# A change to a kernel

A Trainium2 kernel in raw Bass. Each change is traced through the code before it is run; then its result is given, and at the end why.

## The inputs

The reference program's inputs, by name, type and shape:

~~~text
x: float32 [8, 256, 288]
cond_1152: float32 [8, 288]
L0_cond_w_qkv: float32 [288, 864]
L0_cond_b_qkv: float32 [864]
L0_cond_w_proj: float32 [288, 288]
L0_cond_b_proj: float32 [288]
L0_cond_w_fc1: float32 [288, 1152]
L0_cond_b_fc1: float32 [1152]
L0_cond_w_fc2: float32 [1152, 288]
L0_cond_b_fc2: float32 [288]
L0_cond_w_ada: float32 [288, 1728]
L0_cond_b_ada: float32 [1728]
L1_cond_P: float32 [288, 64]
L1_cond_W: float32 [2016, 288]
L1_cond_b: float32 [2016]
~~~

## The kernel

This version passes the check below. Parts that the changes do not touch are left out, as marked.

~~~python
from contextlib import ExitStack
import numpy as np
import concourse.bass as bass
from concourse import mybir
B, N, D = 8, 256, 288
H = 16
HD = D // H
HID = 4 * D
R = 64
P128 = 128
KB, KP = 3, 96
NT = N // P128
FT = HID // P128
HG, GH = 4, 4
# ... lines 15 to 17 left out
PER_SAMPLE_SQ = 3
SQUARINGS = (B - 1) * PER_SAMPLE_SQ
QR_STEPS = R // B
LN_EPS = 1e-6
KIND = {"shift_a": 0, "scale_a": 1, "gate_a": 2, "shift_f": 3, "scale_f": 4, "gate_f": 5}
MOD = ["shift_a", "scale_a", "shift_f", "scale_f"]
WCHUNK = 4
CHUNKS = R // WCHUNK
Q4 = B // 2
def at_least(engine, semaphore, value):
    if isinstance(value, int) and value <= 0:
        return
    engine.wait_ge(semaphore, value)
# ... lines 31 to 33 left out
def build(nc, t):
# ... lines 35 to 37 left out
    with ctx:
        def sb(name, shape, dt=f32, where=ctx):
            return where.enter_context(nc.sbuf_tensor(name, shape, dt))
        def sem(name):
            return ctx.enter_context(nc.semaphore(name))
        ident = sb("ident", [P128, P128])
        sel = sb("sel", [P128, P128])
        wqkv_hi, wqkv_lo = sb("wqkv_hi", [KP, KB, 3 * D], f32r), sb("wqkv_lo", [KP, KB, 3 * D], f32r)
        wfc1_hi, wfc1_lo = sb("wfc1_hi", [KP, KB, HID], f32r), sb("wfc1_lo", [KP, KB, HID], f32r)
        wfc2_hi, wfc2_lo = sb("wfc2_hi", [P128, FT, D], f32r), sb("wfc2_lo", [P128, FT, D], f32r)
        wproj = sb("wproj", [P128, HG, D])
        bqk = sb("bqk", [P128, 6])
        bv = sb("bv", [P128, D])
        bfc1 = sb("bfc1", [P128, FT])
        bfc2 = sb("bfc2", [P128, D])
        mod = sb("mod", [KP, len(MOD) * KB, B])
# ... lines 54 to 60 stand in the diff
        striu = sb("striu", [R, R])
# ... lines 62 to 67 stand in the diff
            .rearrange("p (q k) -> p q k", q=Q4)
        rowmask = sb("rowmask", [KP, KB, R + 1])
        Pm = sb("Pm", [KP, KB, R + 1])
# ... lines 71 to 75 left out
        gates = sb("gates", [B, 2 * D])
        wada = sb("wada", [KP, KB, 6 * D], f32, setup_ctx)
        raw_qkv = sb("raw_qkv", [KP, KB, 3 * D], f32, setup_ctx)
        raw_fc1 = sb("raw_fc1", [KP, KB, HID], f32, setup_ctx)
        raw_fc2 = sb("raw_fc2", [P128, FT, D], f32, setup_ctx)
# ... lines 81 to 85 left out
        o_nrm = sb("o_nrm", [P128, HG, N])
        skew_ctx = ExitStack()
        wskew = sb("wskew", [KP, 3, KB, WCHUNK, R], f32, skew_ctx)
# ... lines 89 to 92 left out
        xa = sb("xa", [P128, NT, D])
        xb = sb("xb", [P128, NT, D])
# ... lines 95 to 98 left out
        h32 = sb("h32", [KP, KB, N])
        h1_hi, h1_lo = sb("h1_hi", [KP, KB, N], f32r), sb("h1_lo", [KP, KB, N], f32r)
        h2_hi, h2_lo = sb("h2_hi", [KP, KB, N], f32r), sb("h2_lo", [KP, KB, N], f32r)
# ... lines 102 to 108 stand in the diff
        gb2 = sb("gb2", [P128, D])
        gated = sb("gated", [P128, 2, D])
        rot_out = probs[0:R, 0:3, :, :, :].rearrange("p a b c n -> p (a b c n)")[:, 0:B * D]\
# ... lines 112 to 118 left out
        x3T = (h32[:], g32[0:KP])
        z_sb = (gated[0:R, 0, 0:N], gated[0:R, 1, 0:N])
        x_fin = (xa, xb)
# ... lines 122 to 141 stand in the diff
        def _(sp):
# ... lines 143 to 174 stand in the diff
            sp.wait_ge(S["gates_stored"], 16)
            load(gate_bc[:], gate_dram[0, :].partition_broadcast(P128), S["gate_in"])
            sp.wait_ge(S["ones_set"], 1)
            sp.wait_ge(S["setup_done"], 1)
# ... lines 179 to 195 left out
            def next_xa(n):
                sp.wait_ge(S["xn1"], n * NT)
                sp.dma_start(xa[:], t["x"][n]).then_inc(S["xa_in"], 16)
            def x3_to_scratch(n):
                sp.wait_ge(S["x3_out"], (n + 1) * NT)
                sp.dma_start(x3_dram[n], xb[:]).then_inc(S["x3_stored"], 16)
            def next_xb(n):
                sp.dma_start(gate_bc[:], gate_dram[bass.ds(n, 1), :].rearrange("o d -> (o d)")
                             .partition_broadcast(P128)).then_inc(S["gate_in"], 16)
                sp.wait_ge(S["x3_stored"], n * 16)
# ... lines 206 to 213 stand in the diff
                if not last_attention:
                    next_xa(i + 2)
                negmax(i + 1)
                x3_to_scratch(i)
                next_xb(i + 1)
# ... lines 219 to 240 left out
        def _(pe):
            def mm(out, lhsT, rhs, start, stop):
                return pe.matmul(out, lhsT, rhs, start=start, stop=stop)
            def mm3(out, lhsT, rhs, start, stop):
# ... lines 245 to 264 stand in the diff
                for f in range(2):
                    last = mm(out(slice(f * R, (f + 1) * R)), lhsT(slice(f * R, (f + 1) * R)),
                              rhs(slice(f * R, (f + 1) * R)), True, True)
# ... lines 268 to 281 stand in the diff
                                  lambda p: rhs[p, q, :])
                return last
            def turned(bk, src):
                for q in range(Q4):
                    last = halves(lambda p: bank[p, bk, q * R:(q + 1) * R], lambda p: src[p, q, :],
                                  lambda p: ident[p, p])
# ... lines 288 to 294 stand in the diff
                    if k == 1:
                        last = halves(lambda p: bank[p, 0, 0:Q4 * R], lambda p: ones[p, :],
                                      lambda p: X[p].rearrange("p b j -> p (b j)"))
                    elif k < EXP_ROUNDS - 1:
# ... lines 299 to 301 left out
                last.then_inc(S["exp_pe"], 1)
            def square(s):
                by_register(pe, S["exp_out"], s + EXP_ROUNDS, S["passed_pe"])
                per_sample(6, 0, XT, X)
                per_sample(6, Q4 * R, X, XT).then_inc(S["exp_pe"], 1)
            def qr(n, k, bk, o):
                pe.wait_ge(S["pivot_out"], n * QR_STEPS + (k + 1))
                for kb in range(KB):
                    mm(bank[0:KP, bk, o:o + R], pivot[:, kb:kb + 1].to_broadcast([KP, KP]), Pm[:, kb, 0:R],
                       kb == 0, kb == KB - 1)
                mm(bank[0:KP, bk, o + R:o + 2 * R], pivot[:, KB:KB + 1].to_broadcast([KP, KP]), Pm[:, 0, 0:R],
                   True, True).then_inc(S["dots_pe"], 1)
# ... lines 314 to 351 left out
            def qk(n, i):
# ... lines 353 to 363 left out
            def v(n):
                for tt in range(NT):
                    for kb in range(KB):
                        last = mm3(bank[:, tt, 0:D], (h1_hi[:, kb, tt * P128:(tt + 1) * P128],
                                                      h1_lo[:, kb, tt * P128:(tt + 1) * P128]),
                                   (wqkv_hi[:, kb, 2 * D:3 * D], wqkv_lo[:, kb, 2 * D:3 * D]), kb == 0, kb == KB - 1)
                    last.then_inc(S["v_pe"], 1)
            def max_scores(n, h):
# ... lines 372 to 381 left out
            def max_transpose(n):
                pe.wait_ge(S["max_out"], (n + 1) * H)
                pe.wait_ge(S["sr_out"], n * QR_STEPS + 5)
                for tt in range(NT):
                    last = pe.transpose(bank[0:H, 7, tt * P128:(tt + 1) * P128], rowmax[:, tt, :], ident[:])
                last.then_inc(S["maxt_pe"], 1)
            def scores(n, i):
                if i == 0:
                    pe.wait_ge(S["nm_in"], (n + 1) * 32)
                    pe.wait_ge(S["ones_in"], 16)
                if i >= 2:
                    pe.wait_ge(S["prob_out"], n * 8 + i - 1)
# ... lines 394 to 397 left out
                last.then_inc(S["st_pe"], 1)
            def pv(n, g):
                pe.wait_ge(S["prob_out"], n * 8 + 2 * g + 2)
# ... lines 401 to 408 stand in the diff
                        last = mm(bank[32 * j:32 * j + 32, 6 + g % 2, 0:N], v_aug[:, tt, h, :],
# ... lines 410 to 417 stand in the diff
                    for g in range(HG):
                        last = mm(bank[:, tt, 0:D], o_nrm[:, g, tt * P128:(tt + 1) * P128], wproj[:, g, :],
                                  g == 0, g == HG - 1)
                    last.then_inc(S["proj_pe"], 1)
# ... lines 422 to 424 left out
            def fc1(n, j):
                if j == 0:
                    pe.wait_ge(S["h2_out"], (n + 1) * KB)
                if j >= 2:
                    pe.wait_ge(S["gelu_out"], n * FT + j - 1)
# ... lines 430 to 434 left out
            def fc2(n, k):
                pe.wait_ge(S["glo_out"], n * FT + k + 1)
                for tt in range(NT):
                    last = mm3(bank[:, tt, 0:D], (g_hi[:, k % NG, tt * P128:(tt + 1) * P128],
# ... lines 439 to 549 stand in the diff
            pe.wait_ge(S["x2_out"], (n + 1) * NT)
            for j in range(1, FT):
                fc1(n, j)
# ... lines 553 to 579 left out
        def _(act):
            def split(raw, hi, arrived, done):
                act.wait_ge(S[arrived], 16)
                act.activation(hi[:], raw[:], ACT.Copy).then_inc(S[done], 1)
            def h1(n):
                for kb in range(KB):
                    act.wait_ge(S["h32_1"], n * KB + (kb + 1))
                    act.activation(h1_hi[:, kb, :], h32[:, kb, :], ACT.Copy).then_inc(S["hhi1"], 1)
            def qk(n):
# ... lines 589 to 594 left out
            def h2(n):
                for kb in range(KB):
                    act.wait_ge(S["h32_2"], n * KB + kb + 1)
                    act.activation(h2_hi[:, kb, :], h32[:, kb, :], ACT.Copy).then_inc(S["hhi2"], 1)
# ... lines 599 to 604 left out
            def o_copy(n, g):
                act.wait_ge(S["pv_pe"], n * HG + g + 1)
                at_least(act, S["nrm_out"], n * HG + g - 1 if g >= 1 else n * HG)
                act.activation(o_raw[:, g % 2, :], bank[:, 6 + g % 2, 0:N], ACT.Copy).then_inc(S["o_out"], 1)
            def attention(n, last_attention):
                for i in range(4):
                    exp(n, i)
                o_copy(n, 0)
                exp(n, 4)
                exp(n, 5)
# ... lines 615 to 623 stand in the diff
                    act.wait_ge(S["fc1_pe"], n * FT + j + 1)
                    if j >= NG:
                        act.wait_ge(S["fc2k_pe"], n * FT + j - 2)
                    act.activation(g32[:, j % NG, :], bank[:, 2 + j % 2, 0:N], ACT.Gelu_apprx_tanh,
                                   bias=bfc1[:, j:j + 1]).then_inc(S["gelu_out"], 1)
                    act.wait_ge(S["gelu_out"], n * FT + j + 1)
                    act.activation(g_hi[:, j % NG, :], g32[:, j % NG, :], ACT.Copy).then_inc(S["ghi_out"], 1)
            def step(i, last_attention):
                qk(i + 1)
                h2(i)
                gelu(i)
                attention(i + 1, last_attention)
            act.wait_ge(S["cond_in"], 16)
# ... lines 637 to 646 stand in the diff
            step(B - 2, True)
            h2(B - 1)
            gelu(B - 1)
            with act.Fori(0, B // 2) as i:
                for u in range(2):
                    act.wait_ge(S["t3_pe"], i * 2 + (u + 1))
                    act.activation(x3T[u][:, 2, :], bank[0:KP, 2 * u + 1, 0:N], ACT.Copy).then_inc(S["x3t_rest"], 1)
                for u in range(2):
                    act.wait_ge(S["z_pe"], i * 2 + (u + 1))
                    act.activation(z_sb[u], bank[0:R, 2 * u + 1, N:2 * N], ACT.Copy).then_inc(S["z_out"], 1)
        @block.gpsimd
        def _(pool):
            def rstd_of(w, n, mv_sem, eps_sem, out_sem):
                by_register(pool, mv_sem, (n + 1) * NT, S["passed_pool"])
# ... lines 661 to 664 left out
            def root(n, k):
                pool.wait_ge(S["sr_out"], n * QR_STEPS + (k + 1))
                pool.tensor_tensor(small[:, 0:1], sr[:, bass.ds(n * QR_STEPS + k, 1)], power[0:KP, 1:2],
                                   ALU.pow).then_inc(S["root_out"], 1)
            def x2_bias(n):
                pool.wait_ge(S["gate_in"], (n + 1) * 16)
                pool.tensor_tensor(gb2[:], gate_bc[:, D:2 * D], bfc2[:], ALU.mult).then_inc(S["gb2_out"], 1)
                pool.wait_ge(S["gb2_out"], n + 1)
                pool.wait_ge(S["xn2"], (n + 1) * NT)
                pool.tensor_tensor(xb[:], xb[:], gb2[:].unsqueeze(1).to_broadcast([P128, NT, D]),
                                   ALU.add).then_inc(S["x2b_out"], 1)
            def g_low(n, j):
# ... lines 677 to 706 stand in the diff
            pool.memset(power[:, 0:1], -0.5)
            pool.memset(power[:, 1:2], 0.5).then_inc(S["pool_set"], 1)
            pool.wait_ge(S["pool_set"], 1)
# ... lines 710 to 721 left out
        def _(dve):
            links = [0]
            def link(ins):
                links[0] += 1
                ins.then_inc(S["link"], 1)
                dve.wait_ge(S["link"], links[0])
            def split_low(raw, hi, lo, done, out):
                dve.wait_ge(S[done], 1)
                dve.tensor_tensor(lo[:], raw[:], hi[:].bitcast(f32), ALU.subtract).then_inc(S[out], 1)
# ... lines 731 to 742 stand in the diff
                    link(dve.tensor_tensor(As[:], XT[:], matrices(0), ALU.subtract))
                    last = dve.scalar_tensor_tensor(X[:], As[:], -1.0, As[:], ALU.mult, ALU.max)
                elif k == 1:
# ... lines 746 to 761 left out
            def square(s):
# ... lines 763 to 778 left out
            QR_1, QR_7 = bank[0:KP, 1, 384:384 + 2 * R], bank[0:KP, 7, 0:2 * R]
            def qr_first(n, k, where):
                dve.wait_ge(S["dots_pe"], n * QR_STEPS + (k + 1))
                dve.tensor_copy(sr[:], where).then_inc(S["sr_out"], 1)
                dve.wait_ge(S["sr_out"], n * QR_STEPS + (k + 1))
                qlink(n, k, 1, dve.tensor_scalar(hs, sr[:, bass.ds(n * QR_STEPS + (k + R), 1)], 0.0, 0.5, ALU.is_ge,
                                                 ALU.subtract))
            def qr_second(n, k):
# ... lines 787 to 843 left out
                    by_register(dve, stat_sem, n * NT + tt + 1, S["passed"])
                    dve.bn_aggr(mv[:, w, tt, :], stats[:, tt, :]).then_inc(mv_sem, 1)
            def norm_apply(n, w, x, rstd_sem, out_sem):
                dve.wait_ge(rstd_sem, n + 1)
                for tt in range(NT):
                    dve.tensor_scalar(xn[:, tt, :], x[:, tt, :], mv[:, w, tt, 0:1], rstd[:, w, tt:tt + 1],
                                      ALU.subtract, ALU.mult).then_inc(out_sem, 1)
# ... lines 851 to 855 left out
            def h1(n):
                dve.wait_ge(S["t1_pe"], n + 1)
                for kb in range(KB):
                    h32_of(n, kb, 0, 0, S["h32_1"])
            def h1_low(n):
                for kb in range(KB):
                    dve.wait_ge(S["hhi1"], n * KB + kb + 1)
                    dve.tensor_tensor(h1_lo[:, kb, :], h32[:, kb, :], h1_hi[:, kb, :].bitcast(f32),
                                      ALU.subtract).then_inc(S["h1_out"], 1)
            def h2(n):
# ... lines 866 to 871 stand in the diff
                                      ALU.subtract).then_inc(S["h2_out"], 1)
            def qk_low(n, i):
                nh = HEADS[i // 2]
                dve.wait_ge(S["qk_hi_out"], n * 6 + i + 1)
                dve.scalar_tensor_tensor(qk_lo[0:nh * HD, i, :], bank[0:nh * HD, 2 + i % 4, 0:N],
                                         bqk[0:nh * HD, i:i + 1], qk_hi[0:nh * HD, i, :].bitcast(f32),
                                         ALU.add, ALU.subtract).then_inc(S["qk_lo_out"], 1)
            def v_out(n):
                for tt in range(NT):
                    dve.wait_ge(S["v_pe"], n * NT + tt + 1)
                    dve.tensor_tensor(v_aug[:, tt, :, 0:HD], bank[:, tt, 0:D].rearrange("p (h d) -> p h d", d=HD),
                                      bv[:].rearrange("p (h d) -> p h d", d=HD), ALU.add).then_inc(S["v_out"], 1)
            def row_max(n, h):
                dve.wait_ge(S["max_pe"], n * H + h + 1)
                dve.tensor_reduce(rowmax[:, :, h], bank[:, 4 + h % 2, :].rearrange("p (t m) -> p t m", t=NT),
                                  AX.X, ALU.max).then_inc(S["max_out"], 1)
            def neg_max(n):
                dve.wait_ge(S["maxt_pe"], n + 1)
                at_least(dve, S["nm_in"], n * 32)
                dve.tensor_scalar(nm_hi[:], bank[0:H, 7, 0:N], -1.0, None, ALU.mult).then_inc(S["nmhi_out"], 1)
                dve.wait_ge(S["nmhi_out"], n + 1)
# ... lines 893 to 900 stand in the diff
                for tt in range(NT):
                    dve.wait_ge(S["proj_pe"], n * NT + tt + 1)
                    dve.tensor_tensor(gated[:, tt, :], bank[:, tt, 0:D], gate_bc[:, 0:D], ALU.mult).then_inc(S["gated1"], 1)
                for tt in range(NT):
                    dve.wait_ge(S["gated1"], n * NT + tt + 1)
                    dve.tensor_tensor(xb[:, tt, :], xb[:, tt, :], gated[:, tt, :], ALU.add).then_inc(S["x2_out"], 1)
            def x3(n):
                dve.wait_ge(S["fc2k_pe"], (n + 1) * FT)
                dve.wait_ge(S["x2b_out"], n + 1)
                for tt in range(NT):
                    dve.tensor_tensor(gated[:, tt, :], bank[:, tt, 0:D], gate_bc[:, D:2 * D], ALU.mult).then_inc(S["gated2"], 1)
# ... lines 912 to 1019 stand in the diff
                    dve.wait_ge(S["t3_pe"], i * 2 + (u + 1))
                    dve.tensor_copy(x3T[u][:, 0:2, :].rearrange("p a n -> p (a n)"),
                                    bank[0:KP, 2 * u, :]).then_inc(S["x3t_out"], 1)
                for u in range(2):
                    for tt in range(NT):
                        dve.wait_ge(S["rot_pe"], i * 4 + (2 * u + tt + 1))
                        dve.tensor_tensor(x_fin[u][:, tt, :], x_fin[u][:, tt, :], bank[:, 4 + 2 * u + tt, 0:D],
                                          ALU.add).then_inc(S["y_out"], 1)
def layouts(a):
# ... lines 1029 to 1041 left out
    for qk in range(2):
# ... lines 1043 to 1048 left out
    b_qk = np.zeros((P128, 6), f)
# ... lines 1050 to 1055 left out
    w_proj = np.zeros((HG, GH, 32, D), f)
    w_proj[:, :, :HD] = np.asarray(a["L0_cond_w_proj"]).reshape(HG, GH, HD, D)
    w_proj[0, 0, HD] = np.asarray(a["L0_cond_b_proj"])
# ... lines 1059 to 1064 left out
    iu, ju = np.triu_indices(R, k=1)
    w = np.zeros((D, R, R), f)
    w[:, ju, iu] = np.asarray(a["L1_cond_W"]).T
# ... lines 1068 to 1074 stand in the diff
        sel[m // 32 * 32 + HD, m] = 1
    o["sel"] = sel
    o["striu"] = np.triu(np.ones((R, R), f), 1)
    o["eye2"] = np.concatenate([np.eye(R, dtype=f), np.eye(R, dtype=f)])
    o["rowmask"] = blocks(np.tril(np.ones((D, R + 1), f)))
    o["thr"] = np.tile((2.0 ** np.arange(SQUARINGS)).astype(f), (P128, 1))
# ... lines 1081 to 1092 left out
~~~

## The check

Each version is built for the chip and then run in the instruction-level simulator with its race detector on. The run must end, and the outputs must be finite and agree with the reference within bounds. A version can fail by a data race, a semaphore race, a deadlock, NaN or inf, wrong values, a read of memory that it has not written, or a refusal by the build. The simulator fills memory that was never written with NaN and refuses most reads of bytes that still belong to an earlier tile.

## Change 1, to the kernel above

~~~diff
--- before.py
+++ after.py
@@ -54,7 +54,7 @@
         scond = sb("scond", [KP, KB, B])
         ones_r = sb("ones_r", [2, N], f32r)
         power = sb("power", [P128, 2])
-        bskew = sb("bskew", [P128, R])
+        bskew = sb("bskew", [P128, R // 2])
         thr = sb("thr", [P128, SQUARINGS])
         ones = sb("ones", [P128, R])
         eye2 = sb("eye2", [P128, R])
@@ -62,6 +62,7 @@
         bada = sb("bada", [KP, len(MOD) * KB])
         As, X, XT = (sb(n, [P128, Q4, R]) for n in ("As", "X", "XT"))
         keep = sb("keep", [P128, Q4, R], i32)
+        X_flat = X[:].rearrange("p q j -> p (q j)")
         norm1, scl = sb("norm1", [P128, Q4]), sb("scl", [P128, Q4])
         fi = sb("fi", [P128, SQUARINGS, Q4], i32)
         flags = keep[:].bitcast(f32).rearrange("p q r -> p (q r)")[:, 0:Q4 * SQUARINGS]\
@@ -102,7 +103,7 @@
         NS = 6
         qk_hi, qk_lo = sb("qk_hi", [6 * HD, NS, N], f32r), sb("qk_lo", [6 * HD, NS, N], f32r)
         o_raw = sb("o_raw", [P128, 2, N])
-        o_inv = sb("o_inv", [P128, 2, N])
+        o_inv = sb("o_inv", [P128, 2, NT, GH])
         rowmax = sb("rowmax", [P128, NT, H])
         nm_hi, nm_lo = sb("nm_hi", [H, N], f32r), sb("nm_lo", [H, N], f32r)
         gate_bc = sb("gate_bc", [P128, 2 * D])
@@ -122,20 +123,20 @@
         bank = ctx.enter_context(nc.psum_tensor("bank", [P128, 8, 512], f32))
         gate_dram = nc.dram_tensor("gate_scratch", (B, 2 * D), f32).ap()
         x3_dram = nc.dram_tensor("x3_scratch", (B, P128, NT, D), f32).ap()
-        names = """consts wada_in cond_in bias_in p_in qkv_in fc1_in fc2_in
-        silu ada_pe gates_pe ada_out gates_out gates_stored hi_qkv hi_fc1 hi_fc2 lo_qkv split_out ones_set ones_in pool_set
-        link setup_done skew_pe skew_out exp_pe exp_out exp_small keep_out passed passed_pe passed_pool
+        names = """consts ident_in wada_in wada_rest cond_in bias_in p_in qkv_in fc1_in fc2_in
+        silu ada_pe gates_pe ada_out gates_out gates_stored hi_qkv hi_fc1 hi_fc2 lo_qkv split_out adab_pe adab_out ones_set ones_in pool_set
+        link setup_done skew_pe skew_sum perm_pe skew_out exp_pe exp_out exp_small keep_out passed passed_pe passed_pool
         pivot_out dots_pe sr_out root_out qr_link refl_out fac_pe fac_out
         xa_in xb_in x3_stored gate_in
         stat1 stat2 mv1 mv2 eps1 eps2 rstd1 rstd2 xn1 xn2 t1_pe t2_pe h32_1 h32_2 hhi1 hhi2 h1_out h2_out
         qk_pe qk_hi_out qk_lo_out v_pe v_out max_pe max_out maxt_pe nmhi_out nm_out nm_in
-        st_pe prob_out pv_pe o_out bc_pe inv_out nrm_out proj_pe gated1 x2_out
+        st_pe prob_out pv_pe o_out sums_pe inv_out bc_pe nrm_out proj_pe gated1 x2_out
         gb2_out x2b_out fc1_pe gelu_out ghi_out glo_out fc2k_pe gated2 x3_out
         fin_in0 fin_in1 t3_pe x3t_out x3t_rest z_pe z_out rot_pe y_out y_stored"""
         S = {n: sem(n) for n in names.split()}
         stack_in = [sem(f"stack_in{i}") for i in range(6)]
         wskew_in = [sem(f"wskew_in{i}") for i in range(3)]
-        N_CONSTS = 8
+        N_CONSTS = 7
         EXP_ROUNDS = TAYLOR + 2
         block = ctx.enter_context(nc.Block())
         @block.sync
@@ -143,32 +144,35 @@
             def load(dst, src, s):
                 sp.dma_start(dst, src).then_inc(s, 16)
             load(scond[:], t["condT"], S["cond_in"])
-            load(wada[:], t["w_ada"], S["wada_in"])
+            load(wada[:, :, 0:2 * D], t["w_ada"][:, :, 0:2 * D], S["wada_in"])
             load(bada[:], t["b_ada"], S["wada_in"])
-            load(gates[:], t["b_gate"], S["wada_in"])
             load(xa[:], t["x"][0], S["xa_in"])
-            load(ident[:], t["ident"], S["consts"])
+            load(ident[:], t["ident"], S["ident_in"])
             load(raw_qkv[:], t["w_qkv"], S["qkv_in"])
-            load(sel[:], t["sel"], S["consts"])
+            load(wada[:, :, 2 * D:6 * D], t["w_ada"][:, :, 2 * D:6 * D], S["wada_rest"])
+            load(gates[:], t["b_gate"], S["wada_rest"])
+            load(raw_fc1[:], t["w_fc1"], S["fc1_in"])
+            load(bqk[:], t["b_qk"], S["bias_in"])
+            load(raw_fc2[:], t["w_fc2"], S["fc2_in"])
+            load(Pm[:], t["P"], S["consts"])
             load(rowmask[:], t["rowmask"], S["consts"])
-            load(thr[:], t["thr"], S["consts"])
-            load(bskew[:], t["b_skew"], S["consts"])
-            load(Pm[:], t["P"], S["consts"])
-            load(eye2[:], t["eye2"], S["consts"])
-            load(striu[:], t["striu"], S["consts"])
-            load(bqk[:], t["b_qk"], S["bias_in"])
-            load(bv[:], t["b_v"].partition_broadcast(P128), S["bias_in"])
-            load(raw_fc1[:], t["w_fc1"], S["fc1_in"])
-            load(raw_fc2[:], t["w_fc2"], S["fc2_in"])
-            load(bfc1[:], t["b_fc1"], S["bias_in"])
-            load(bfc2[:], t["b_fc2"].partition_broadcast(P128), S["bias_in"])
-            load(wproj[:], t["w_proj"], S["bias_in"])
-            load(xb[:], t["x"][0], S["xb_in"])
             def skew_load(c):
                 if c >= 3:
                     sp.wait_ge(S["skew_pe"], c - 2)
                 load(wskew[:, c % 3], t["w_skew"][:, :, c * WCHUNK:(c + 1) * WCHUNK, :], wskew_in[c % 3])
             for c in range(3):
+                skew_load(c)
+            load(sel[:], t["sel"], S["consts"])
+            load(thr[:], t["thr"], S["consts"])
+            load(bskew[:], t["b_skew"], S["consts"])
+            load(eye2[:], t["eye2"], S["consts"])
+            load(striu[:], t["striu"], S["consts"])
+            load(bv[:], t["b_v"].partition_broadcast(P128), S["bias_in"])
+            load(bfc1[:], t["b_fc1"], S["bias_in"])
+            load(bfc2[:], t["b_fc2"].partition_broadcast(P128), S["bias_in"])
+            load(wproj[:], t["w_proj"], S["bias_in"])
+            load(xb[:], t["x"][0], S["xb_in"])
+            for c in range(3, CHUNKS):
                 skew_load(c)
             sp.wait_ge(S["gates_out"], 1)
             load(gate_dram, gates[:], S["gates_stored"])
@@ -206,8 +210,6 @@
                 sp.dma_start(xb[:], t["x"][n]).then_inc(S["xb_in"], 16)
             stack(0)
             next_xa(1)
-            for c in range(3, CHUNKS):
-                skew_load(c)
             negmax(0)
             def step(i, last_attention):
                 stack(i + 1)
@@ -245,20 +247,19 @@
                 mm(out, lhsT[0], rhs[0], start, False)
                 mm(out, lhsT[0], rhs[1], False, False)
                 return mm(out, lhsT[1], rhs[0], False, stop)
-            def ada():
-                pe.wait_ge(S["silu"], 1)
-                pe.wait_ge(S["wada_in"], 48)
-                for m, name in enumerate(MOD):
+            def ada(m0, done):
+                for m in range(m0, m0 + 2):
                     for fb in range(KB):
-                        c = KIND[name] * D + fb * KP
+                        c = KIND[MOD[m]] * D + fb * KP
                         o = (m * KB + fb) * B
                         for kb in range(KB):
-                            last = mm(bank[0:KP, 2, o:o + B], wada[:, kb, c:c + KP], scond[:, kb, :],
+                            last = mm(bank[0:KP, 2 + m0 // 2, o:o + B], wada[:, kb, c:c + KP], scond[:, kb, :],
                                       kb == 0, kb == KB - 1)
-                last.then_inc(S["ada_pe"], 1)
+                last.then_inc(S[done], 1)
+            def gate_rows():
                 for g, name in enumerate(("gate_a", "gate_f")):
                     for kb in range(KB):
-                        last = mm(bank[0:B, 3 + g, 0:D], scond[:, kb, :],
+                        last = mm(bank[0:B, 4 + g, 0:D], scond[:, kb, :],
                                   wada[:, kb, KIND[name] * D:(KIND[name] + 1) * D], kb == 0, kb == KB - 1)
                 last.then_inc(S["gates_pe"], 1)
             def halves(out, lhsT, rhs):
@@ -268,14 +269,21 @@
                 return last
             def skew(c):
                 pe.wait_ge(wskew_in[c % 3], 16 * (c // 3 + 1))
-                at_least(pe, S["skew_out"], c - 1)
-                for jj in range(WCHUNK):
+                for jj in range(0, WCHUNK, 2):
                     for kb in range(KB):
-                        for f in range(2):
-                            last = mm(bank[f * R:(f + 1) * R, 6 + c % 2, jj:Q4 * WCHUNK:WCHUNK],
-                                      wskew[:, c % 3, kb, jj, :], scond[:, kb, f * Q4:(f + 1) * Q4],
-                                      kb == 0, kb == KB - 1)
+                        pair = (c * WCHUNK + jj) // 2
+                        last = mm(bank[:, 6, pair:B * R // 2:R // 2],
+                                  wskew[:, c % 3, kb, jj:jj + 2, :].rearrange("p j i -> p (j i)"), scond[:, kb, :],
+                                  kb == 0, kb == KB - 1)
                 last.then_inc(S["skew_pe"], 1)
+            def skew_place():
+                pe.wait_ge(S["skew_sum"], 1)
+                for odd in range(2):
+                    for f in range(2):
+                        half = slice(odd * R, (odd + 1) * R)
+                        last = mm(bank[f * R:(f + 1) * R, 7, odd:Q4 * R:2], ident[half, half],
+                                  X_flat[half, f * Q4 * R // 2:(f + 1) * Q4 * R // 2], True, True)
+                last.then_inc(S["perm_pe"], 1)
             def per_sample(bk, o, lhsT, rhs):
                 for q in range(Q4):
                     last = halves(lambda p: bank[p, bk, o + q * R:o + (q + 1) * R], lambda p: lhsT[p, q, :],
@@ -288,7 +296,7 @@
                 return last
             def exp_round(k):
                 if k == 0:
-                    pe.wait_ge(S["skew_out"], CHUNKS)
+                    pe.wait_ge(S["skew_out"], 1)
                     last = turned(0, XT)
                 else:
                     pe.wait_ge(S["exp_out"], k)
@@ -401,8 +409,10 @@
                 if g == 0:
                     pe.wait_ge(S["v_out"], (n + 1) * NT)
                     pe.wait_ge(S["nm_out"], n + 1)
+                if g == 1:
+                    pe.wait_ge(S["sr_out"], n * QR_STEPS + 6)
                 if g >= 2:
-                    pe.wait_ge(S["inv_out"], n * HG + g - 1)
+                    pe.wait_ge(S["nrm_out"], n * HG + g - 1)
                 for tt in range(NT):
                     for j in range(GH):
                         h = GH * g + j
@@ -410,8 +420,18 @@
                                   probs[:, h // 2 % 4, h % 2, tt, :], tt == 0, tt == NT - 1)
                 last.then_inc(S["pv_pe"], 1)
             def sums(n, g):
-                pe.wait_ge(S["o_out"], n * HG + g + 1)
-                mm(bank[:, 6 + g % 2, N:2 * N], sel[:], o_raw[:, g % 2, :], True, True).then_inc(S["bc_pe"], 1)
+                pe.wait_ge(S["o_out"], n * HG + (g + 1))
+                for tt in range(NT):
+                    last = mm(bank[:, 6 + g % 2, N + tt * GH:N + (tt + 1) * GH],
+                              o_raw[:, g % 2, tt * P128:(tt + 1) * P128], sel[:, 0:P128:32], True, True)
+                last.then_inc(S["sums_pe"], 1)
+            def spread(n, g):
+                pe.wait_ge(S["inv_out"], n * HG + (g + 1))
+                for tt in range(NT):
+                    for j in range(GH):
+                        last = mm(bank[32 * j:32 * j + 32, 6 + g % 2, N + tt * P128:N + (tt + 1) * P128],
+                                  o_inv[:, g % 2, tt, j:j + 1].to_broadcast([P128, 32]), ident[:], True, True)
+                last.then_inc(S["bc_pe"], 1)
             def proj(n):
                 pe.wait_ge(S["nrm_out"], (n + 1) * HG)
                 for tt in range(NT):
@@ -439,111 +459,106 @@
                                                   g_lo[:, k % NG, tt * P128:(tt + 1) * P128]),
                                (wfc2_hi[:, k, :], wfc2_lo[:, k, :]), k == 0, k == FT - 1)
                 last.then_inc(S["fc2k_pe"], 1)
-            def attention(n, first, last_attention):
-                def exp_of_first(*rounds):
-                    for k in rounds if first else ():
-                        exp_round(k)
+            def attention(n, last_attention):
                 scores(n, 0)
                 scores(n, 1)
-                exp_of_first(0)
-                if not first:
-                    pe.wait_ge(S["x3_out"], n * NT)
-                qr(n, 5, 1, 384)
+                qr(n, 5, 7, 0)
                 scores(n, 2)
-                exp_of_first(1)
                 scores(n, 3)
-                exp_of_first(2)
                 pv(n, 0)
-                exp_of_first(3)
                 scores(n, 4)
-                exp_of_first(4)
                 scores(n, 5)
-                exp_of_first(5)
+                sums(n, 0)
+                at_least(pe, S["x3_out"], n * NT)
+                qr(n, 6, 1, 384)
                 pv(n, 1)
-                exp_of_first(6)
-                sums(n, 0)
-                qr(n, 6, 1, 384)
-                exp_of_first(7)
+                spread(n, 0)
                 scores(n, 6)
                 if not last_attention:
-                    if first:
-                        pe.wait_ge(S["exp_out"], 8)
                     pe.wait_ge(S["sr_out"], n * QR_STEPS + 7)
                     t1(n + 1)
                 scores(n, 7)
-                if first:
-                    pe.wait_ge(S["h32_1"], 2 * KB)
-                exp_of_first(8, 9)
+                sums(n, 1)
                 pv(n, 2)
-                exp_of_first(10)
-                sums(n, 1)
+                spread(n, 1)
                 if not last_attention:
                     pe.wait_ge(S["h32_1"], (n + 2) * KB)
                 qr(n, 7, 1, 384)
-                exp_of_first(11)
+                sums(n, 2)
                 pv(n, 3)
-                sums(n, 2)
+                spread(n, 2)
                 sums(n, 3)
+            MAX_HEADS = [(), (0, 1), (2, 3), (4, 5), (6, 7), (8, 9), (10, 11, 12), (13, 14, 15), ()]
             def step(i, last_attention):
                 n = i + 1
-                pe.wait_ge(S["inv_out"], n * HG)
+                qk(n, 0)
+                spread(i, 3)
+                qk(n, 1)
+                pe.wait_ge(S["sr_out"], n * QR_STEPS)
                 proj(i)
                 qr(n, 0, 7, 0)
-                for k in range(3):
-                    qk(n, k)
-                qr(n, 1, 7, 0)
-                for k in range(3, 6):
+                for k in range(2, 6):
                     qk(n, k)
                 pe.wait_ge(S["qk_lo_out"], n * 6 + 4)
                 t2(i)
+                qr(n, 1, 7, 0)
                 pe.wait_ge(S["x2_out"], (i + 1) * NT)
                 v(n)
-                qr(n, 2, 7, 0)
                 pe.wait_ge(S["qk_lo_out"], n * 6 + 6)
                 fc1(i, 0)
                 for j in range(1, FT):
                     fc1(i, j)
                     if j == 2:
                         pe.wait_ge(S["v_out"], (n + 1) * NT)
+                    if j == FT - 1:
+                        max_transpose(n)
                     if j >= 2:
                         fc2(i, j - 2)
-                    max_scores(n, 2 * j - 2)
-                    max_scores(n, 2 * j - 1)
-                    if j in (2, 4):
+                    for h in MAX_HEADS[j]:
+                        max_scores(n, h)
+                    if j in (1, 3, 5):
                         qr(n, 2 + j // 2, 7, 0)
-                    if j in (1, 3, 5):
-                        square(i * PER_SAMPLE_SQ + j // 2)
-                max_transpose(n)
+                    if j in (2, 4, 6):
+                        square(i * PER_SAMPLE_SQ + (j // 2 - 1))
                 fc2(i, FT - 2)
                 fc2(i, FT - 1)
-                attention(n, False, last_attention)
-            ada()
-            pe.wait_ge(S["consts"], 16 * N_CONSTS)
+                attention(n, last_attention)
+            pe.wait_ge(S["silu"], 1)
+            pe.wait_ge(S["wada_in"], 32)
+            ada(0, "ada_pe")
+            pe.wait_ge(S["ident_in"], 16)
             t1(0)
+            pe.wait_ge(S["wada_rest"], 32)
+            ada(2, "adab_pe")
+            gate_rows()
             pe.wait_ge(S["lo_qkv"], 1)
             pe.wait_ge(S["gates_out"], 1)
             for k in range(6):
                 qk(0, k)
-            v(0)
-            pe.wait_ge(S["pool_set"], 1)
-            pe.wait_ge(S["v_out"], NT)
             for c in range(CHUNKS):
                 skew(c)
-                if c == 0:
-                    pe.wait_ge(S["qk_lo_out"], 6)
-                max_scores(0, c)
-                if c % 3 == 2:
-                    qr(0, c // 3, 1, 384)
-            pe.wait_ge(S["skew_out"], CHUNKS)
+                if c % 4 == 2:
+                    qr(0, c // 4, 1, 384)
+            pe.wait_ge(S["sr_out"], 4)
+            v(0)
+            skew_place()
+            pe.wait_ge(S["pool_set"], 1)
+            pe.wait_ge(S["consts"], 16 * N_CONSTS)
+            pe.wait_ge(S["v_out"], NT)
+            qr(0, 4, 1, 384)
+            for h in range(H):
+                if h < EXP_ROUNDS:
+                    exp_round(h)
+                max_scores(0, h)
+            pe.wait_ge(S["exp_out"], EXP_ROUNDS)
             max_transpose(0)
-            attention(0, True, False)
+            attention(0, False)
             with pe.Fori(0, B - 2) as i:
                 step(i, False)
-            def last_step():
-                i, n = B - 2, B - 1
-                step(i, True)
-            last_step()
+            step(B - 2, True)
             n = B - 1
+            spread(n, 3)
+            pe.wait_ge(S["sr_out"], R)
             proj(n)
             t2(n)
             fc1(n, 0)
@@ -615,9 +630,9 @@
                 o_copy(n, 1)
                 exp(n, 6)
                 exp(n, 7)
-                o_copy(n, 2)
                 if not last_attention:
                     h1(n + 1)
+                o_copy(n, 2)
                 o_copy(n, 3)
             def gelu(n):
                 for j in range(FT):
@@ -637,10 +652,10 @@
             act.activation(scond[:], scond[:], ACT.Silu).then_inc(S["silu"], 1)
             split(raw_qkv, wqkv_hi, "qkv_in", "hi_qkv")
             h1(0)
+            split(raw_fc1, wfc1_hi, "fc1_in", "hi_fc1")
+            split(raw_fc2, wfc2_hi, "fc2_in", "hi_fc2")
             act.wait_ge(S["bias_in"], 16 * 5)
             qk(0)
-            split(raw_fc1, wfc1_hi, "fc1_in", "hi_fc1")
-            split(raw_fc2, wfc2_hi, "fc2_in", "hi_fc2")
             attention(0, False)
             with act.Fori(0, B - 2) as i:
                 step(i, False)
@@ -677,30 +692,20 @@
                 pool.wait_ge(S["ghi_out"], n * FT + j + 1)
                 pool.tensor_tensor(g_lo[:, j % NG, :], g32[:, j % NG, :], g_hi[:, j % NG, :].bitcast(f32),
                                    ALU.subtract).then_inc(S["glo_out"], 1)
-            def normalize(n, g):
-                pool.wait_ge(S["inv_out"], n * HG + (g + 1))
-                pool.tensor_tensor(o_nrm[:, g, :], o_raw[:, g % 2, :], o_inv[:, g % 2, :],
-                                   ALU.mult).then_inc(S["nrm_out"], 1)
             def attention(n, last_attention):
                 if not last_attention:
                     rstd_of(0, n + 1, S["mv1"], S["eps1"], S["rstd1"])
-                root(n, 5)
-                normalize(n, 0)
-                root(n, 6)
-                normalize(n, 1)
-                root(n, 7)
-                normalize(n, 2)
-                normalize(n, 3)
+                for k in range(5, 8):
+                    root(n, k)
             def step(i, last_attention):
                 n = i + 1
                 root(n, 0)
                 rstd_of(1, i, S["mv2"], S["eps2"], S["rstd2"])
                 root(n, 1)
                 x2_bias(i)
-                root(n, 2)
                 for j in range(FT):
                     g_low(i, j)
-                    if j in (2, 4):
+                    if j in (1, 3, 5):
                         root(n, 2 + j // 2)
                 attention(n, last_attention)
             pool.memset(ones[:], 1.0)
@@ -731,12 +736,13 @@
             eye_q = eye2[:].unsqueeze(1).to_broadcast([P128, Q4, R])
             def matrices(bk, o=0):
                 return bank[:, bk, o:o + Q4 * R].rearrange("p (q j) -> p q j", j=R)
-            def skew(c):
-                cols = slice(c * WCHUNK, (c + 1) * WCHUNK)
-                dve.wait_ge(S["skew_pe"], c + 1)
-                dve.tensor_tensor(XT[:, :, cols], bank[:, 6 + c % 2, 0:Q4 * WCHUNK].rearrange("p (q j) -> p q j", q=Q4),
-                                  bskew[:, cols].unsqueeze(1).to_broadcast([P128, Q4, WCHUNK]),
-                                  ALU.add).then_inc(S["skew_out"], 1)
+            def skew_sum():
+                dve.wait_ge(S["skew_pe"], CHUNKS)
+                dve.tensor_tensor(X_flat.rearrange("p (b k) -> p b k", b=B),
+                                  bank[:, 6, 0:B * R // 2].rearrange("p (b k) -> p b k", b=B),
+                                  bskew[:].unsqueeze(1).to_broadcast([P128, B, R // 2]), ALU.add).then_inc(S["skew_sum"], 1)
+                dve.wait_ge(S["perm_pe"], 1)
+                dve.tensor_copy(XT[:], matrices(7)).then_inc(S["skew_out"], 1)
             def exp_round(k):
                 dve.wait_ge(S["exp_pe"], k + 1)
                 if k == 0:
@@ -866,6 +872,7 @@
                 dve.wait_ge(S["t2_pe"], n + 1)
                 for kb in range(KB):
                     h32_of(n, kb, 4, 2, S["h32_2"])
+            def h2_low(n):
                 for kb in range(KB):
                     dve.wait_ge(S["hhi2"], n * KB + kb + 1)
                     dve.tensor_tensor(h2_lo[:, kb, :], h32[:, kb, :], h2_hi[:, kb, :].bitcast(f32),
@@ -893,8 +900,13 @@
                 dve.scalar_tensor_tensor(nm_lo[:], bank[0:H, 7, 0:N], -1.0, nm_hi[:].bitcast(f32), ALU.mult,
                                          ALU.subtract).then_inc(S["nm_out"], 1)
             def inverse(n, g):
+                dve.wait_ge(S["sums_pe"], n * HG + (g + 1))
+                dve.reciprocal(o_inv[:, g % 2].rearrange("p t j -> p (t j)"),
+                               bank[:, 6 + g % 2, N:N + NT * GH]).then_inc(S["inv_out"], 1)
+            def normalize(n, g):
                 dve.wait_ge(S["bc_pe"], n * HG + (g + 1))
-                dve.reciprocal(o_inv[:, g % 2, :], bank[:, 6 + g % 2, N:2 * N]).then_inc(S["inv_out"], 1)
+                dve.tensor_tensor(o_nrm[:, g, :], o_raw[:, g % 2, :], bank[:, 6 + g % 2, N:2 * N],
+                                  ALU.mult).then_inc(S["nrm_out"], 1)
             def x2(n):
                 dve.wait_ge(S["gate_in"], (n + 1) * 16)
                 dve.wait_ge(S["xb_in"], (n + 1) * 16)
@@ -912,108 +924,116 @@
                 for tt in range(NT):
                     dve.wait_ge(S["gated2"], n * NT + tt + 1)
                     dve.tensor_tensor(xb[:, tt, :], xb[:, tt, :], gated[:, tt, :], ALU.add).then_inc(S["x3_out"], 1)
-            def attention(n, first, last_attention):
-                def exp_of_first(*rounds):
-                    for k in rounds if first else ():
-                        exp_round(k)
+            def attention(n, last_attention):
                 if not last_attention:
                     norm_stats(n + 1, 0, xa, S["stat1"], S["mv1"])
                     norm_apply(n + 1, 0, xa, S["rstd1"], S["xn1"])
-                exp_of_first(0)
-                qr_first(n, 5, QR_1)
+                qr_first(n, 5, QR_7)
                 qr_second(n, 5)
-                exp_of_first(1, 2, 3, 4, 5, 6)
                 inverse(n, 0)
                 qr_first(n, 6, QR_1)
+                normalize(n, 0)
                 qr_second(n, 6)
-                exp_of_first(7)
                 if not last_attention:
                     h1(n + 1)
-                exp_of_first(8, 9, 10)
                 inverse(n, 1)
-                qr_first(n, 7, QR_1)
-                exp_of_first(11)
+                normalize(n, 1)
                 if not last_attention:
                     h1_low(n + 1)
+                qr_first(n, 7, QR_1)
                 inverse(n, 2)
-                qr_second(n, 7)
+                normalize(n, 2)
                 inverse(n, 3)
             def step(i, last_attention):
                 n = i + 1
+                normalize(i, 3)
+                qr_second(i, 7)
+                qk_low(n, 0)
+                qk_low(n, 1)
                 x2(i)
                 qr_first(n, 0, QR_7)
                 norm_stats(i, 1, xb, S["stat2"], S["mv2"])
-                qk_low(n, 0)
+                qk_low(n, 2)
                 qr_second(n, 0)
-                qk_low(n, 1)
                 norm_apply(i, 1, xb, S["rstd2"], S["xn2"])
-                qk_low(n, 2)
+                for k in range(3, 6):
+                    qk_low(n, k)
+                h2(i)
                 qr_first(n, 1, QR_7)
-                qk_low(n, 3)
+                h2_low(i)
+                v_out(n)
                 qr_second(n, 1)
-                qk_low(n, 4)
-                qk_low(n, 5)
-                h2(i)
-                v_out(n)
-                qr_first(n, 2, QR_7)
                 for h in range(H):
                     row_max(n, h)
-                    if h in (0, 4, 8):
+                    if h in (1, 5, 9):
+                        qr_first(n, 2 + h // 4, QR_7)
+                    if h in (2, 6, 10):
                         qr_second(n, 2 + h // 4)
-                    if h in (3, 7):
-                        qr_first(n, 3 + h // 4, QR_7)
-                    if h in (1, 5, 9):
-                        square(i * PER_SAMPLE_SQ + h // 4)
+                    if h in (3, 7, 12):
+                        square(i * PER_SAMPLE_SQ + (h // 4 if h < 12 else 2))
                 neg_max(n)
                 x3(i)
-                attention(n, False, last_attention)
+                attention(n, last_attention)
             dve.memset(ones_r[:].bitcast(f32), 1.0).then_inc(S["ones_set"], 1)
             norm_stats(0, 0, xa, S["stat1"], S["mv1"])
-            dve.wait_ge(S["wada_in"], 48)
-            dve.wait_ge(S["ada_pe"], 1)
-            link(dve.tensor_tensor(mod[:], bank[0:KP, 2, 0:len(MOD) * KB * B].rearrange("p (m b) -> p m b", b=B),
-                                   bada[:].unsqueeze(2).to_broadcast([KP, len(MOD) * KB, B]), ALU.add))
-            for m in (1, 3):
-                link(dve.tensor_scalar(mod[:, m * KB:(m + 1) * KB, :], mod[:, m * KB:(m + 1) * KB, :], 1.0, None, ALU.add))
+            def modulation(m0, done):
+                dve.wait_ge(S[done], 1)
+                rows = slice(m0 * KB, (m0 + 2) * KB)
+                link(dve.tensor_tensor(mod[:, rows, :],
+                                       bank[0:KP, 2 + m0 // 2, m0 * KB * B:(m0 + 2) * KB * B]
+                                       .rearrange("p (m b) -> p m b", b=B),
+                                       bada[:, rows].unsqueeze(2).to_broadcast([KP, 2 * KB, B]), ALU.add))
+                scale = mod[:, (m0 + 1) * KB:(m0 + 2) * KB, :]
+                link(dve.tensor_scalar(scale, scale, 1.0, None, ALU.add))
+            norm_apply(0, 0, xa, S["rstd1"], S["xn1"])
+            dve.wait_ge(S["wada_in"], 32)
+            modulation(0, "ada_pe")
+            h1(0)
+            split_low(raw_qkv, wqkv_hi, wqkv_lo, "hi_qkv", "lo_qkv")
+            h1_low(0)
+            dve.wait_ge(S["wada_rest"], 32)
+            modulation(2, "adab_pe")
             dve.wait_ge(S["gates_pe"], 1)
-            dve.tensor_tensor(gates[:].rearrange("p (g d) -> p g d", g=2), bank[0:B, 3:5, 0:D],
+            dve.tensor_tensor(gates[:].rearrange("p (g d) -> p g d", g=2), bank[0:B, 4:6, 0:D],
                               gates[:].rearrange("p (g d) -> p g d", g=2), ALU.add).then_inc(S["gates_out"], 1)
-            norm_apply(0, 0, xa, S["rstd1"], S["xn1"])
-            split_low(raw_qkv, wqkv_hi, wqkv_lo, "hi_qkv", "lo_qkv")
-            h1(0)
-            h1_low(0)
+            split_low(raw_fc1, wfc1_hi, wfc1_lo, "hi_fc1", "split_out")
             dve.wait_ge(S["consts"], 16 * N_CONSTS)
+            dve.wait_ge(S["ident_in"], 16)
             pivot_of(slice(0, 1))
             dve.wait_ge(S["bias_in"], 16 * 5)
             for k in range(6):
                 qk_low(0, k)
-            split_low(raw_fc1, wfc1_hi, wfc1_lo, "hi_fc1", "split_out")
             split_low(raw_fc2, wfc2_hi, wfc2_lo, "hi_fc2", "split_out")
             dve.wait_ge(S["split_out"], 2)
             dve.memset(v_aug[:], 1.0).then_inc(S["setup_done"], 1)
             dve.wait_ge(S["setup_done"], 1)
+            for k in range(4):
+                qr_first(0, k, QR_1)
+                qr_second(0, k)
             v_out(0)
-            for c in range(CHUNKS):
-                skew(c)
-                row_max(0, c)
-                if c % 3 == 2:
-                    qr_first(0, c // 3, QR_1)
-                    qr_second(0, c // 3)
+            skew_sum()
+            qr_first(0, 4, QR_1)
+            qr_second(0, 4)
+            for h in range(H):
+                if h < EXP_ROUNDS:
+                    exp_round(h)
+                row_max(0, h)
             neg_max(0)
-            attention(0, True, False)
+            attention(0, False)
             with dve.Fori(0, B - 2) as i:
                 step(i, False)
             step(B - 2, True)
             n = B - 1
+            normalize(n, 3)
+            qr_second(n, 7)
             x2(n)
             norm_stats(n, 1, xb, S["stat2"], S["mv2"])
             norm_apply(n, 1, xb, S["rstd2"], S["xn2"])
             h2(n)
+            h2_low(n)
             dve.tensor_copy(small[0:1, 11:12], small[0:1, 0:1]).then_inc(S["fac_out"], 1)
             for k in range(FT + 3):
                 factor(k)
-                if k == FT:
-                    x3_at = k
             x3(n)
             with dve.Fori(0, B // 2) as i:
                 for u in range(2):
@@ -1068,7 +1088,7 @@
     o["w_skew"] = np.ascontiguousarray(w.reshape(KB, KP, R, R).transpose(1, 0, 2, 3))
     b = np.zeros((R, R), f)
     b[iu, ju] = np.asarray(a["L1_cond_b"])
-    o["b_skew"] = np.concatenate([b, b])
+    o["b_skew"] = np.concatenate([b[:, 0::2], b[:, 1::2]])
     o["ident"] = np.eye(P128, dtype=f)
     sel = np.zeros((P128, P128), f)
     for m in range(P128):
~~~

### Trace

1. Hunks in order.
- Buffers: bskew shrinks to [128,32], X_flat views X, and o_inv becomes [128,2,NT,GH].
- Semaphores: ident_in, wada_rest, adab_pe/adab_out, skew_sum, perm_pe and sums_pe are added; N_CONSTS becomes 7.
- SP: loads are reordered and every skew load precedes the gates store.
- PE: ada is split over banks 2 and 3, and gates move to banks 4 and 5. Skew gathers in bank 6 and is placed through bank 7. sums/spread replace the broadcast sum. pv, attention, step and the preamble are reordered.
- ACT: fc splits run before qk(0), and h1 before o_copy 2.
- Pool: normalize is removed and roots move.
- DVE: normalize arrives, h2_low splits off, modulation is split, squares and QR steps move.
- Host: b_skew becomes even columns over odd columns.

2. Load counts. consts: Pm, rowmask, sel, thr, bskew, eye2, striu = 7. bias_in: bqk, bv, bfc1, bfc2, wproj = 5, against `16 * 5`. wada_in: the first 2D columns and bada = 32. wada_rest: the other columns and gates = 32. ident has its own wait on PE and DVE. All agree.

3. Can SP block the preamble? `skew_load(15)` waits skew_pe 13, and PE reaches skew after qk(0), which needs bias_in; those loads are issued before the c ≥ 3 loop. Slot c%3 is refilled after skew_pe c-2, so chunk c-3 is finished. Stacks and negmax now come after all skew loads, but max_scores also comes after skew. No cycle.

4. Modulation. For m0=2 the PE offset starts at (2*3)*8 = 48 in bank 3; DVE reads bank 3, 48:96, rows 6:12. shift_a and scale_a are KIND 0 and 1, inside the first 2D columns. h1(0) uses only that half. Gates read `bank[0:B, 4:6, 0:D]`, matching `4 + g`. qk(0) overwrites banks 2 to 5 after gates_out, which DVE raises after both modulation reads.

5. Skew arithmetic. lhsT is [96,128] and rhs [96,8]; output columns `pair:256:32` are 8 elements, with partition odd*64+i and column b*32+k. Each kb group is closed before the next starts, so clearing the bank's bits does no harm. bskew row odd*64+i, column k holds b[i,2k+odd]: right. In skew_place, X_flat index f*128+q*32+k goes to column q*64+2k+odd on half f, which is the old XT layout. ident[half,half] and X_flat[half] start on the same partition.

6. Could skew_place collide with itself? The odd=0 matmuls use row tile 0 and odd=1 uses row tile 64, and both write bank 7 on the same quadrants. The Trainium skill's PSUM page warns that two TensorE writes from different row tiles to one bank and quadrant can collide on silicon. No semaphore separates them; only one queue and one matmul to the other half stand between. The columns are disjoint, so no value depends on their order. Whether the check flags a pair on one engine is not shown by the code. This stays a residual risk.

7. Preamble banks. qr(0,0..3) follow c = 2, 6, 10, 14 in bank 1; PE waits sr_out 4 before v(0) writes banks 0 and 1. v_out NT precedes qr(0,4) and exp round 0. The removed `qk_lo_out` 6 wait: DVE runs qk_low, then split_out and setup_done waits, then v_out. VectorE's queue is strict FIFO, and the split_out wait, met by later DVE work, sits before v_out, so v_out NT covers the bank 4 and 5 reads. X is rewritten only after perm_pe. exp_out 12 and sr_out 5 stand before bank 7 is reused by max_transpose(0). Exp lines 299 to 301 are left out; banks 0 and 1 have no other user there except QR step 4, read by DVE before exp round 0.

8. Attention, n=0 then middle n. qr 5 in bank 7 follows scores 0, which waits nm_in (n+1)*32; the producer of nm_in is left out, though those DMAs carry neg_max's result. pv 1 waits sr_out n*8+6. x3_out n*NT stands before qr 6 reuses bank 1. sums 0 needs o_out n*4+1, inverse 0 needs sums_pe, spread 0 needs inv_out, and normalize 0 needs bc_pe. PE reaches qr 6, pv 1 and spread 0 in the order DVE needs. pv 2 waits nrm_out n*4+1; pv 3 waits n*4+2. o_copy g waits n*4+g-1 for g ≥ 1 and n*4 for g = 0, which protects o_raw slot g%2. ACT h1 before o_copy 2 needs h32_1, produced after t1, while PE does not need o_out 3 until sums 2. No cycle.

9. Normalisation operands. `sel[:, 0:P128:32]` picks rows 32j+18, so sums yields [token,j]. spread's K=128, M=32 product with ident gives inv[token,j] on 32 partitions and fills N:2N over eight matmuls. DVE normalize has one PSUM input. o_inv slot g%2 is rewritten after normalize g-2 waited bc_pe. Legal and correct.

10. Step boundary. qk(n,0) writes bank 2 after pv 3 waited prob_out n*8 of the preceding sample, so old score reads are done. spread(i,3) is consumed by normalize(i,3). proj waits sr_out n*8 (bank 1) and nrm_out n*4, which also frees bank 7 for qr(n,0). qr_second(i,7) supplies its pivot. For the last sample sr_out R = 64 = 7*8+8.

11. Main loop. PE heads: j=1: 0,1, then qr 2; j=2: 2,3, then square 0; j=3: 4,5, qr 3; j=4: 6,7, square 1; j=5: 8,9, qr 4; j=6: 10 to 12, square 2; j=7: 13 to 15. DVE takes qr at h 1, 5, 9 and squares at 3, 7, 12 in the same order. Pool's root 2 lies before g_low 2; fc2 2 needs that at j=4, after qr 2. Root 4 precedes g_low 6, needed at j=8 after qr 4. max_transpose at j=8 finds max_out (n+1)*16 reachable and sr_out n*8+5 met. Bank 6's squares are read before neg_max, whose nm_out guards pv 0.

12. h2_low still follows hhi2 before h32 is rewritten by h1. The new o_inv and bskew are smaller, so space falls. Normalize(i,3) is before x2(i), and x2 waits proj_pe before o_nrm is next overwritten.

13. No failing trip follows from the printed lines. The riskiest new access is the bank 7 spread/normalize traffic, closed by `S["nrm_out"]` in pv and by proj's wait. The row-tile pair of step 6 and unseen stack waits leave some doubt. The forecast is that the version passes.

Verdict before the run: it passes the check (chance of passing: 80 in 100).

### Result

The version failed with a data race.

~~~text
PsumBankConflict: PSUM bank conflict (core 0): PE WRITE(bank) and the earlier PE WRITE(bank) both use PSUM bank 7, partitions 0-31, and nothing orders them: the earlier instruction is PE instruction #233 and engine PE is only synchronized with PE instructions through #232. PSUM collision: two Tensor Engine matmuls from different row tiles (stationary operands at SBUF partitions 0 and 64, tiling mode 64x64) write the same PSUM bank quadrant (partitions 0-63 and 0-63) without ordering. The PE array runs different row tiles of one tiling mode concurrently; on trn2 this is NRT error 1004 (PSUM_COLLISION) at 4 or more fp32 columns per matmul and silently wrong sums at 1-2 columns.
Prior Instruction I-616 :  PE Matmult wait:S[skew_sum]>=1 out=[dt.float32@bank_set+3584:[[4096, 64], [2, 128]]] in=[dt.float32@X_set:[[256, 64], [1, 128]], dt.float32@ident_set:[[128, 64], [1, 64]]] start_tensor_calc=True stop_tensor_calc=True tile_size=(64, 64) tile_position=(0, 0) 
Current Instruction I-618 :  PE Matmult out=[dt.float32@bank_set+3585:[[4096, 64], [2, 128]]] in=[dt.float32@X_set+16384:[[256, 64], [1, 128]], dt.float32@ident_set+8256:[[128, 64], [1, 64]]] start_tensor_calc=True stop_tensor_calc=True tile_size=(64, 64) tile_position=(64, 0) 
~~~

## Why change 1 failed

Another version passed the same check. Against the failing version:

~~~diff
--- before.py
+++ after.py
@@ -281,7 +281,7 @@
                 for odd in range(2):
                     for f in range(2):
                         half = slice(odd * R, (odd + 1) * R)
-                        last = mm(bank[f * R:(f + 1) * R, 7, odd:Q4 * R:2], ident[half, half],
+                        last = mm(bank[f * R:(f + 1) * R, 7 - odd, 0:Q4 * R // 2], ident[half, half],
                                   X_flat[half, f * Q4 * R // 2:(f + 1) * Q4 * R // 2], True, True)
                 last.then_inc(S["perm_pe"], 1)
             def per_sample(bk, o, lhsT, rhs):
@@ -742,7 +742,10 @@
                                   bank[:, 6, 0:B * R // 2].rearrange("p (b k) -> p b k", b=B),
                                   bskew[:].unsqueeze(1).to_broadcast([P128, B, R // 2]), ALU.add).then_inc(S["skew_sum"], 1)
                 dve.wait_ge(S["perm_pe"], 1)
-                dve.tensor_copy(XT[:], matrices(7)).then_inc(S["skew_out"], 1)
+                for odd in range(2):
+                    last = dve.tensor_copy(XT[:, :, odd:R:2],
+                                           bank[:, 7 - odd, 0:Q4 * R // 2].rearrange("p (q k) -> p q k", q=Q4))
+                last.then_inc(S["skew_out"], 1)
             def exp_round(k):
                 dve.wait_ge(S["exp_pe"], k + 1)
                 if k == 0:
~~~

`skew_place` runs four matmuls with 64 contraction rows and 64 output partitions. The row tile follows `odd`, through `ident[half, half]` and `X_flat[half, ...]`. The column tile follows `f`, through `bank[f * R:(f + 1) * R, 7, odd:Q4 * R:2]`.

For `f = 0`, I-616 (`odd = 0`) runs at tile position (0, 0) and I-618 (`odd = 1`) at (64, 0). Each writes 128 columns of bank 7 on partitions 0-63. The interleaved columns do not matter, because a collision goes by bank and quadrant. Only `S["skew_sum"]` is awaited, before the first matmul; nothing orders the two row tiles. The `f = 1` pair has the same shape on partitions 64-127; the message does not name it.

The repair writes `bank[f * R:(f + 1) * R, 7 - odd, 0:Q4 * R // 2]`, giving each row tile its own bank. The old sums in bank 6 are already read when `skew_sum` arrives. DVE now copies both banks, interleaving through `XT[:, :, odd:R:2]`. This removes the shared bank, so it is a cure.

A chip would be harmed too. The Trainium skill's PSUM page reports error 1004 for two TensorE writes from different row tiles of one tiling mode into one bank and quadrant at 4 or more fp32 columns per matmul, and the message states the same rule. This kernel on a chip: not run.

The trace in hindsight. Step 6 found the exact place: "odd=0 matmuls use row tile 0 and odd=1 uses row tile 64, and both write bank 7 on the same quadrants". It then set this aside because "no value depends on their order" and because it was unclear whether the check flags one engine.

Both reasons miss the rule. The collision depends on bank and quadrant, not on columns, and the PSUM page counts this same-engine pair as a measured hardware error. The count `Q4 * R // 2` is 128 columns, far above 4. The interposed `f = 1` matmul uses row tile 0 and waits for nothing in the other row tile. Since the check runs with its race detector on and a data race fails a version, the pair should have decided the forecast.

Step 13 repeated the fault: "No failing trip follows from the printed lines", and it ranked the bank 7 spread/normalize traffic as riskier. Step 5 had rightly checked the arithmetic and the start partitions, but not the tiles' shared bank. The semaphore and bank counts of the other steps stand on recount.

To carry over. When a change splits a matmul by contraction rows, list row tile, bank and output quadrant for each piece. Two row tiles of one tiling mode that meet in one bank and quadrant with no wait or explicit drain between them collide, even in disjoint columns on the one PE queue.
